# A change to a kernel

A Trainium2 kernel in raw Bass. Each change is traced through the code before it is run; then its result is given, and at the end why.

## The inputs

From the reference program:

~~~python
kernel_name = 'mk_xattn_ffn_d1_seqx_r8_817af8'
~~~

The reference program's inputs, by name, type and shape:

~~~text
x: float32 [8, 256, 128]
ctx_1024: float32 [8, 256, 128]
L0_xattn_Wi_w: float32 [8, 384]
L0_xattn_Wi_b: float32 [8]
L0_xattn_Wf_w: float32 [8, 384]
L0_xattn_Wf_b: float32 [8]
L0_xattn_gn_w: float32 [128]
L0_xattn_gn_b: float32 [128]
L0_ffn_router_w: float32 [128, 8]
L0_ffn_w1: float32 [8, 128, 128]
L0_ffn_w2: float32 [8, 128, 128]
L0_ffn_shared_gate_up: float32 [128, 256]
L0_ffn_shared_down: float32 [128, 128]
L0_ffn_shared_gate_w: float32 [128, 1]
~~~

## The kernel

This version passes the check below. Parts that the changes do not touch are left out, as marked.

~~~python
import numpy as np
from contextlib import ExitStack
import concourse.bass as bass
from concourse import mybir
B, S, D = 8, 256, 128
H, HD = 8, 16
E = 8
P = 128
C = 64
NT = B * S // P
TPB = S // P
NC = S // C
VW = HD + 1
HW = H * VW
BH = B * H
GRP = 4
NG = NT // GRP
HB = B // 2
HR = HB * H
EPS = 1e-5
NEG = -1e30
K_ID, K_BLK, K_TRI, K_IOTA, K_ONE, K_EPS, K_HALF = 0, 128, 136, 200, 208, 209, 210
K_MASK = K_HALF + 16
K_COLS = K_MASK + H * VW
def xattn_moe(nc, x_d, ctx_d, wi_d, wf_d, bi_d, bf_d, gnw_d, gnb_d, router_d, gate_d, w1_d, w2_d, gu_d,
              down_d, const_d, sel_d, m_scratch, out_d):
    f32, f16, u32 = mybir.dt.float32, mybir.dt.float16, mybir.dt.uint32
    ALU, ACT, AX = mybir.AluOpType, mybir.ActivationFunctionType, mybir.AxisListType
    ctx = ExitStack()
    with ctx:
        def sb(name, shape, dt=f32):
            return ctx.enter_context(nc.sbuf_tensor(name, shape, dt))
        def sem(name):
            return ctx.enter_context(nc.semaphore(name))
        const = sb("const", [P, K_COLS])
# ... lines 36 to 41 stand in the diff
        kT2 = sb("kT2", [P, 2, B * S], f16)
        v2 = sb("v2", [P, 2, NT, H, VW], f16)
        wg = sb("wg", [2 * H, 3 * D])
# ... lines 45 to 49 left out
        gnw = sb("gnw", [P, D])
        gnb = sb("gnb", [P, D])
        w1 = sb("w1", [P, E + 2, D])
        w12 = sb("w12", [P, 2, E + 2, D], f16)
        w2 = sb("w2", [P, E + 1, D])
        wr = sb("wr", [P, E + 1])
        wr2 = sb("wr2", [P, 2, E + 1], f16)
        st1 = sb("st1", [P, NT, 6])
        mv1 = sb("mv1", [P, NT, 2])
# ... lines 59 to 73 left out
        tok = sb("tok", [P, 10, B, H])
        T_G, T_EM, T_WQ, T_WK = 0, 2, 4, 6
        qblk = sb("qblk", [P, 2, 2, H, S], f16)
        mb = sb("mb", [P, 2, TPB, H, C])
        dd = sb("dd", [P, 2, TPB, H, C])
        ct = sb("ct", [P, 2, TPB, H, C])
        ct2 = sb("ct2", [P, 2, 2, TPB, H, C], f16)
        kw = sb("kw", [P, 2, 4, H, VW])
# ... lines 82 to 99 stand in the diff
        mv2 = sb("mv2", [P, TPB, 2])
        ve2 = sb("ve2", [P, TPB])
        rs2 = sb("rs2", [P, TPB])
        xn = sb("xn", [P, TPB, D])
        xnT2 = sb("xnT2", [P, 2, S], f16)
        lg = sb("lg", [P, TPB, E + 1])
        top = sb("top", [P, TPB, 8])
        tix = sb("tix", [P, TPB, 8], u32)
        lm = sb("lm", [P, TPB, E + 1])
# ... lines 109 to 115 stand in the diff
        hh = sb("hh", [P, 2, 2, S])
        up = sb("up", [P, S])
        hc = sb("hc", [P, 2, 2, S])
        yT = sb("yT", [P, S])
        ob = sb("ob", [P, 2, TPB, D])
        ident = const[:, K_ID:K_ID + P]
# ... lines 122 to 126 left out
        neghalf = const[:, K_HALF:K_HALF + 16]
        bank = [ctx.enter_context(nc.psum_tensor(f"bank{i}", [P, 512], f32)) for i in range(8)]
        pS = bank[0:2]
# ... lines 130 to 135 stand in the diff
        m_out, m_in, q_in, out_done = sem("m_out"), [sem("m_in0"), sem("m_in1")], \
            [sem("q_in0"), sem("q_in1")], [sem("out_done0"), sem("out_done1")]
        zeros_set, ones_set = sem("zeros_set"), sem("ones_set")
        var1_ready, rstd1_ready, q_ready = sem("var1_ready"), sem("rstd1_ready"), sem("q_ready")
        qT_done, kT_done, qT_hi, kT_hi, qT_lo, kT_lo = (sem(n) for n in (
            "qT_done", "kT_done", "qT_hi", "kT_hi", "qT_lo", "kT_lo"))
        qT_copied = sem("qT_copied")
        v_hi, v_lo = sem("v_hi"), sem("v_lo")
        wgT_done, wg_split = sem("wgT_done"), sem("wg_split")
        gates_done, gtok_ready, gateT_done = sem("gates_done"), sem("gtok_ready"), sem("gateT_done")
        abs_ready, ln_ready, act_chain = sem("abs_ready"), sem("ln_ready"), sem("act_chain")
        m_ready, negR_ready, md_ready, fac_ready = sem("m_ready"), sem("negR_ready"), sem("md_ready"), \
            sem("fac_ready")
        tokT_done, tok_ready = sem("tokT_done"), sem("tok_ready")
        w1_hi, w1_lo = sem("w1_hi"), sem("w1_lo")
        dve_chain, pool_chain = sem("dve_chain"), sem("pool_chain")
        expo0_ready = sem("expo0_ready")
        kw_ready, expo_ready, decay_ready, xg_ready = sem("kw_ready"), sem("expo_ready"), \
            sem("decay_ready"), sem("xg_ready")
# ... lines 155 to 161 stand in the diff
        xnT_done, xnT_hi, xnT_lo = sem("xnT_done"), sem("xnT_hi"), sem("xnT_lo")
        logits_done, lg_ready, lm_ready, ex_ready, comb_ready = sem("logits_done"), sem("lg_ready"), \
            sem("lm_ready"), sem("ex_ready"), sem("comb_ready")
        combT_done, cT_ready = sem("combT_done"), sem("cT_ready")
        hid_done, cb_done, silu_ready, hc_ready, down_done = sem("hid_done"), sem("cb_done"), \
            sem("silu_ready"), sem("hc_ready"), sem("down_done")
        yT_ready, back_done, ob_ready = sem("yT_ready"), sem("back_done"), \
            sem("ob_ready")
# ... lines 170 to 172 left out
        HSESS = E // 2 + 1
        block = ctx.enter_context(nc.Block())
        def store(sp, b):
            sp.wait_ge(ob_ready, b + 1)
            sp.dma_start(o_v[:, b * TPB:(b + 1) * TPB, :], ob[:, b % 2]).then_inc(out_done[b % 2], 16)
# ... lines 178 to 190 left out
        def ct_low(eng, k):
            return eng.tensor_tensor(
                ct2[:, k, 1].rearrange("p t h i -> p (t h i)"), ct[:, k].rearrange("p t h i -> p (t h i)"),
                ct2[:, k, 0].rearrange("p t h i -> p (t h i)"), ALU.subtract)
# ... lines 195 to 197 left out
        def _(sp):
            def tiles(g):
                a = g * GRP
                sp.dma_start(xs[:, a:a + GRP, :], x_v[:, a:a + GRP, :]).then_inc(x_in[g], 16)
                sp.dma_start(cx[:, a:a + GRP, :], c_v[:, a:a + GRP, :]).then_inc(ctx_in[g], 16)
# ... lines 203 to 211 left out
            sp.dma_start(gnw[:, :], gnw_d).then_inc(gn_in, 16)
# ... lines 213 to 220 left out
            def q_planes(b):
# ... lines 222 to 225 left out
                if b >= 2:
                    sp.wait_ge(scores_done, TPB * (b - 1))
# ... lines 228 to 262 left out
            for k in range(2):
                sp.wait_ge(out_done[k], 16 * (B // 2))
        @block.gpsimd
        def _(pool):
            G = nc.gpsimd
            G.memset(v2[:, 0, :, :, HD:VW], 1.0).then_inc(ones_set, 1)
            G.memset(v2[:, 1, :, :, HD:VW], 0.0).then_inc(ones_set, 1)
            G.memset(wk[:, :, :], 0.0).then_inc(ones_set, 1)
            G.memset(wq[:, 0:C], 0.0).then_inc(ones_set, 1)
            G.memset(ti[0:C, 0, :, :], 0.0).then_inc(ones_set, 1)
            G.memset(cT2[:, :], 0.0).then_inc(ones_set, 1)
            G.memset(qblk[:, 1].rearrange("p a h s -> p (a h s)").bitcast(f32), 0.0).then_inc(zeros_set, 1)
            pool.wait_ge(consts_in, 16)
            def inverse_root(g):
                pool.wait_ge(var1_ready, g + 1)
                s = slice(g * GRP, (g + 1) * GRP)
                G.tensor_tensor(rs1[:, s], ve1[:, s], neghalf[:, 0:GRP], ALU.pow).then_inc(rstd1_ready, 1)
# ... lines 280 to 286 stand in the diff
                    pool.wait_ge(ct_ready, TPB * (b - 1))
                if b == HB:
                    pool.wait_ge(tok_ready, 2)
                for t in range(TPB if b >= 1 else 1):
                    ins = mask_tile(G, b, t)
                ins.then_inc(pool_chain, 1)
            def exponent(b):
                k = b % 2
                pool.wait_ge(pool_chain, b + 1)
                pool.wait_ge(m_in[k], 32 * (b // 2 + 1))
# ... lines 297 to 308 stand in the diff
            def residual_bias(b):
                if b >= 2:
                    pool.wait_ge(x2_ready, b - 1)
# ... lines 312 to 323 stand in the diff
            values_low(0)
            inverse_root(3)
            pool.wait_ge(tok_ready, 1)
            masked_g(0)
            exponent(0)
            weighted_values(0)
            masked_g(1)
            exponent(1)
            weighted_values(1)
            pool.wait_ge(gn_in, 32)
            residual_bias(0)
            pool.wait_ge(w1_hi, 1)
            G.tensor_tensor(w12[:, 1], w1[:, :, :], w12[:, 0], ALU.subtract).then_inc(w1_lo, 1)
            for b in range(B):
# ... lines 338 to 362 stand in the diff
                A.copy(kT2[:, 0, s], CBANK[g][:, :]).then_inc(kT_hi, 1)
            def q_high(g):
                s = slice(g * GRP * P, (g + 1) * GRP * P)
                act.wait_ge(qT_done, g + 1)
                A.copy(qT2[:, 0, s], QBANK[g][:, :]).then_inc(qT_hi, 1)
                A.copy(qT[:, s], QBANK[g][:, :]).then_inc(qT_copied, 1)
            def softplus(hf):
                r = slice(hf * HR, (hf + 1) * HR)
                act.wait_ge(gatew_in, 64)
                act.wait_ge(gateT_done, hf + 1)
                A.activation(absf[r, :], bank[6][r, S:2 * S], ACT.Abs, bias=bf[r, :]).then_inc(abs_ready, 1)
                act.wait_ge(abs_ready, hf + 1)
                A.activation(ef[r, :], absf[r, :], ACT.Exp, scale=-1.0).then_inc(act_chain, 1)
                act.wait_ge(act_chain, hf + 1)
                A.activation(lf[r, :], ef[r, :], ACT.Ln, bias=one[r, :]).then_inc(ln_ready, 1)
            def factors(hf):
                r = slice(hf * HR, (hf + 1) * HR)
                act.wait_ge(negR_ready, hf + 1)
                for n in range(NC - 1):
                    A.activation(wk[r, n, 0:(n + 1) * C], gg[r, 0:(n + 1) * C], ACT.Exp,
                                 bias=negR[r, n:n + 1])
                    A.activation(wq[r, (n + 1) * C:(n + 2) * C], mm[r, (n + 1) * C:(n + 2) * C],
                                 ACT.Exp, bias=mm[r, (n + 1) * C - 1:(n + 1) * C], scale=-1.0)
                act.wait_ge(md_ready, hf + 1)
                A.activation(em[r, :], md[r, :], ACT.Exp, scale=-1.0).then_inc(fac_ready, 1)
            def decay(b):
# ... lines 389 to 391 left out
                f = dd[:, b % 2].rearrange("p t h i -> p (t h i)")
                A.activation(f, f, ACT.Exp).then_inc(decay_ready, 1)
            def ct_high(b):
                k = b % 2
                act.wait_ge(ct_ready, TPB * (b + 1))
                if b >= 2:
                    act.wait_ge(intra_done, TPB * (b - 1))
                A.copy(ct2[:, k, 0].rearrange("p t h i -> p (t h i)"),
# ... lines 400 to 406 stand in the diff
            def silu(b, s):
                n = HSESS * b + s
                act.wait_ge(hid_done, n + 1)
                if n >= 2:
                    act.wait_ge(hc_ready, n - 1)
                w = 2 * S if s < HSESS - 1 else S
                A.activation(hh[:, n % 2].rearrange("p e s -> p (e s)")[:, 0:w], pH[n % 2][:, 0:w],
                             ACT.Silu).then_inc(silu_ready, 1)
            ctx_high(0)
# ... lines 416 to 423 stand in the diff
            factors(0)
            act.wait_ge(ffn_in, 16 * 7)
            A.copy(w12[:, 0], w1[:, :, :]).then_inc(w1_hi, 1)
# ... lines 427 to 462 stand in the diff
            pe.wait_ge(consts_in, 16)
            def turn_ctx(g):
                pe.wait_ge(ctx_in[g], 16)
                for t in range(GRP):
                    ins = pe.transpose(CBANK[g][:, t * P:(t + 1) * P], cx[:, g * GRP + t], ident)
                ins.then_inc(kT_done, 1)
            def turn_q(g):
                pe.wait_ge(q_ready, g + 1)
                for t in range(GRP):
                    ins = pe.transpose(QBANK[g][:, t * P:(t + 1) * P], q[:, g * GRP + t, :], ident)
                ins.then_inc(qT_done, 1)
            def gates(g):
                pe.wait_ge(qT_lo, g + 1)
                pe.wait_ge(kT_lo, g + 1)
                for t in range(g * GRP, (g + 1) * GRP):
                    o = bank[4][:, t * 16:(t + 1) * 16]
                    s = slice(t * P, (t + 1) * P)
# ... lines 480 to 503 left out
            def scores(b, t):
                k = b % 2
                pe.wait_ge(q_in[k], 16 * H * (b // 2 + 1))
                if b >= 1:
                    pe.wait_ge(ct_ready, TPB * (b - 1) + t + 1)
                for i, (u, v) in enumerate(PAIR):
                    for half in range(2):
                        n = 2 * t + half
                        a = b * S + n * C
                        ins = pe.matmul(pS[t][half * C:(half + 1) * C, :], kT2[:, u, a:a + C],
                                        qblk[:, k, v, :, n * C:(n + 1) * C],
                                        start=(i == 0), stop=(i == 2))
                ins.then_inc(scores_done, 1)
            def states(b):
                k = b % 2
                pe.wait_ge(kw_ready, b + 1)
                if b >= 1:
                    pe.wait_ge(y_ready, b)
# ... lines 522 to 525 left out
            def intra(b, t):
                k = b % 2
                if t == 0:
                    pe.wait_ge(ct_lo, b + 1)
                    pe.wait_ge(v_lo, b * TPB // GRP + 1)
                    if b >= 1:
                        pe.wait_ge(y_ready, b)
                for h in range(H):
                    for i, (u, v) in enumerate(PAIR):
                        for half in range(2):
                            r = slice(half * C, (half + 1) * C)
                            ins = pe.matmul(pP[r, t * HW + h * VW:t * HW + (h + 1) * VW],
                                            ct2[r, k, u, t, h, :], v2[r, v, b * TPB + t, h, :],
                                            start=(i == 0), stop=(i == 2))
                ins.then_inc(intra_done, 1)
            def inter(b):
                k = b % 2
                pe.wait_ge(cst_ready, b + 1)
                for n in range(1, NC):
                    t, half = n // 2, n % 2
                    a = b * S + n * C
                    ins = pe.matmul(pC[half * C:(half + 1) * C, t * HW:(t + 1) * HW], qT[:, a:a + C],
                                    cst[:, k, n - 1].rearrange("p h v -> p (h v)"), start=True, stop=True)
# ... lines 549 to 571 stand in the diff
                if n >= 2:
                    pe.wait_ge(silu_ready, n - 1)
                    if (n - 2) % HSESS == HSESS - 1:
                        pe.wait_ge(hc_ready, n - 1)
                for j in range(2):
                    for i, (u, v) in enumerate(PAIR):
                        ins = pe.matmul(pH[n % 2][:, j * S:(j + 1) * S], w12[:, u, 2 * s + j], xnT2[:, v],
                                        start=(i == 0), stop=(i == 2))
                ins.then_inc(hid_done, 1)
            def weights(b, s):
# ... lines 582 to 588 stand in the diff
                                    start=True, stop=True)
                ins.then_inc(cb_done, 1)
            def down(b, s):
# ... lines 592 to 598 stand in the diff
                ins.then_inc(down_done, 1)
            def back(b):
                pe.wait_ge(yT_ready, b + 1)
                for t in range(TPB):
                    ins = pe.transpose(pY[:, t * P:(t + 1) * P], yT[:, t * P:(t + 1) * P], ident)
                ins.then_inc(back_done, 1)
# ... lines 605 to 608 left out
            for i in range(3):
                ins = pe.transpose(bank[5][:, i * 16:(i + 1) * 16], wg[:, i * D:(i + 1) * D],
                                   ident[0:2 * H, 0:2 * H])
# ... lines 612 to 620 left out
            scores(0, 0)
            scores(0, 1)
# ... lines 623 to 625 left out
            pe.wait_ge(qT_lo, 3)
            states(0)
# ... lines 628 to 671 stand in the diff
            V = nc.vector
            chain = [0]
            def step(ins):
                chain[0] += 1
                ins.then_inc(dve_chain, 1)
            def settle():
                dve.wait_ge(dve_chain, chain[0])
            def link(ins):
                step(ins)
                settle()
            def over(ap, n):
                m = ap.shape[1]
                return ap.rearrange("p (m o) -> p m o", o=1).to_broadcast([ap.shape[0], m, n])
            def stats(g):
                dve.wait_ge(x_in[g], 16)
                for t in range(g * GRP, (g + 1) * GRP):
# ... lines 688 to 693 left out
                V.tensor_scalar(ve1[:, s], mv1[:, s, 1], EPS, None, ALU.add).then_inc(var1_ready, 1)
            def low(g):
                s = slice(g * GRP * P, (g + 1) * GRP * P)
                dve.wait_ge(kT_hi, g + 1)
                V.tensor_tensor(kT2[:, 1, s], CBANK[g][:, :], kT2[:, 0, s], ALU.subtract).then_inc(kT_lo, 1)
# ... lines 699 to 709 left out
            def gate_rows(hf):
                r = slice(hf * HR, (hf + 1) * HR)
# ... lines 712 to 714 left out
                link(V.tensor_scalar(mf[r, :], gf, bf[r, :], 0.0, ALU.add, ALU.min))
                dve.wait_ge(ln_ready, hf + 1)
                link(V.tensor_tensor_scan(csum[r, :], mf[r, :], lf[r, :], 0.0, ALU.add, ALU.subtract))
                link(V.scalar_tensor_tensor(gg[r, :], gi, bi[r, :], csum[r, :], ALU.add, ALU.subtract))
# ... lines 719 to 721 left out
                V.tensor_scalar(negR[r, :], mm[r, C - 1::C], -1.0, None, ALU.mult).then_inc(negR_ready, 1)
                V.tensor_tensor(md[r, :], csum[r, :], mm[r, :], ALU.add).then_inc(md_ready, 1)
            def token_factors(hf):
                dve.wait_ge(tokT_done, hf + 1)
# ... lines 726 to 731 stand in the diff
            normalise(dve, 0)
            normalise(dve, 1)
            low(0)
            dve.wait_ge(wgT_done, 1)
            link(V.tensor_copy(wgT[:, :, :].rearrange("p i g -> p (i g)"), bank[5][:, 0:48]))
            step(V.tensor_copy(wgs[:, 0], wgT[:, 0]))
            link(V.tensor_tensor(wgs[:, 1], wgT[:, 1], wgT[:, 2], ALU.add))
            link(V.tensor_copy(wg2[:, 0], wgs[:, :, :]))
            V.tensor_tensor(wg2[:, 1], wgs[:, :, :], wg2[:, 0], ALU.subtract).then_inc(wg_split, 1)
# ... lines 741 to 747 left out
            normalise(dve, 3)
            token_factors(0)
# ... lines 750 to 770 stand in the diff
                    dve.wait_ge(inter_done, b - 1)
                V.tensor_tensor(cst[:, b % 2].rearrange("p n h v -> p n (h v)"),
# ... lines 773 to 819 stand in the diff
                settle()
                for t in range(TPB):
# ... lines 822 to 841 stand in the diff
                settle()
                V.tensor_tensor(lm[:, :, 0:E], lg[:, :, 0:E], over(top[:, :, 0], E), ALU.subtract)\
                    .then_inc(lm_ready, 1)
                for t in range(TPB):
                    step(V.max_index(tix[:, t], top[:, t], lg[:, t, 0:E]))
                settle()
                it = iota.rearrange("p (o e) -> p o e", o=1).to_broadcast([P, TPB, E])
                step(V.tensor_tensor(eq1[:, :, :], it, over(tix[:, :, 0], E), ALU.is_equal))
# ... lines 850 to 865 stand in the diff
                dve.wait_ge(silu_ready, n + 1)
                dve.wait_ge(cb_done, n + 1)
                if n >= 2:
                    dve.wait_ge(down_done, n - 1)
                if s < HSESS - 1:
                    V.tensor_tensor(hc[:, n % 2].rearrange("p e s -> p (e s)"), pB[:, :],
                                    hh[:, n % 2].rearrange("p e s -> p (e s)"), ALU.mult)\
                        .then_inc(hc_ready, 1)
# ... lines 874 to 925 stand in the diff
    c[:, K_ID:K_ID + P] = np.eye(P)
    c[p, K_BLK + p // HD] = 1
# ... lines 928 to 930 left out
    c[:, K_EPS] = EPS
    c[:, K_HALF:K_HALF + 16] = -0.5
    for h in range(H):
        c[h * HD:(h + 1) * HD, K_MASK + h * VW:K_MASK + (h + 1) * VW] = HD ** -0.5
# ... lines 935 to 950 left out
             ("gnw", _np.tile(a["L0_xattn_gn_w"], (P, 1))), ("gnb", _np.tile(a["L0_xattn_gn_b"], (P, 1))),
# ... lines 952 to 964 left out
~~~

## The check

Each version is built for the chip and then run in the instruction-level simulator with its race detector on. The run must end, and the outputs must be finite and agree with the reference within bounds. A version can fail by a data race, a semaphore race, a deadlock, NaN or inf, wrong values, a read of memory that it has not written, or a refusal by the build. The simulator fills memory that was never written with NaN and refuses most reads of bytes that still belong to an earlier tile.

## Change 1, to the kernel above

~~~diff
--- before.py
+++ after.py
@@ -36,6 +36,8 @@
         sel = sb("sel", [64, E + 1, P], f16)
         xs = sb("xs", [P, NT, D])
         cx = sb("cx", [P, NT, D])
+        vsum = sb("vsum", [P, NT * H])
+        vc = sb("vc", [P, NT, D])
         q = sb("q", [P, NT, D])
         qT = sb("qT", [P, B * S])
         qT2 = sb("qT2", [P, 2, B * S], f16)
@@ -82,18 +84,14 @@
         cst = sb("cst", [P, 2, NC - 1, H, VW])
         ti = sb("ti", [P, TPB, H, VW])
         y = sb("y", [P, TPB, H, VW])
-        ssum = sb("ssum", [P, TPB * H])
-        rr = sb("rr", [P, TPB * H])
-        r2 = sb("r2", [P, TPB * H])
-        mean = sb("mean", [P, TPB * H])
-        yc = sb("yc", [P, TPB * H, HD])
+        den = sb("den", [P, TPB, H])
+        den2 = sb("den2", [P, TPB, H])
         sq = sb("sq", [P, TPB * H, HD])
         vs = sb("vs", [P, TPB * H])
         ve = sb("ve", [P, TPB * H])
         rstd = sb("rstd", [P, TPB * H])
-        fac = sb("fac", [P, TPB * H])
+        yw = sb("yw", [P, TPB, D])
         yn = sb("yn", [P, TPB, D])
-        yw = sb("yw", [P, TPB, D])
         xg = sb("xg", [P, 2, TPB, D])
         x2 = sb("x2", [P, 2, TPB, D])
         st2 = sb("st2", [P, TPB, 6])
@@ -109,7 +107,7 @@
         ex = sb("ex", [P, TPB, E + 1])
         eq1 = sb("eq1", [P, TPB, E])
         eq2 = sb("eq2", [P, TPB, E])
-        den = sb("den", [P, TPB, 2])
+        sden = sb("sden", [P, TPB, 2])
         rden = sb("rden", [P, TPB, 2])
         comb = sb("comb", [P, TPB, E + 1])
         cT2 = sb("cT2", [64, S], f16)
@@ -130,6 +128,7 @@
         pP, pC, pY = bank[2], bank[3], bank[4]
         pH = bank[5:7]
         pB = bank[7]
+        pX = pS[1]
         consts_in, gatew_in, gn_in, ffn_in = sem("consts_in"), sem("gatew_in"), sem("gn_in"), sem("ffn_in")
         x_in = [sem(f"x_in{g}") for g in range(NG)]
         ctx_in = [sem(f"ctx_in{g}") for g in range(NG)]
@@ -155,7 +154,8 @@
         scores_done, ct_ready, ct_hi, ct_lo = sem("scores_done"), sem("ct_ready"), sem("ct_hi"), sem("ct_lo")
         state_done, cst_ready, intra_done, inter_done, y_ready = sem("state_done"), sem("cst_ready"), \
             sem("intra_done"), sem("inter_done"), sem("y_ready")
-        yc_ready, sq_ready, ve_ready, rstd_ready = sem("yc_ready"), sem("sq_ready"), sem("ve_ready"), \
+        vc_ready, back_copied, cT_hi = sem("vc_ready"), sem("back_copied"), sem("cT_hi")
+        yw_ready, sq_ready, ve_ready, rstd_ready = sem("yw_ready"), sem("sq_ready"), sem("ve_ready"), \
             sem("rstd_ready")
         x2_ready, ve2_ready, rs2_ready, xn_ready = sem("x2_ready"), sem("ve2_ready"), sem("rs2_ready"), \
             sem("xn_ready")
@@ -280,7 +280,7 @@
             def values_low(g):
                 pool.wait_ge(v_hi, g + 1)
                 a = slice(g * GRP, (g + 1) * GRP)
-                G.tensor_tensor(v2[:, 1, a, :, 0:HD], cx[:, a].rearrange("p t (h d) -> p t h d", h=H),
+                G.tensor_tensor(v2[:, 1, a, :, 0:HD], vc[:, a].rearrange("p t (h d) -> p t h d", h=H),
                                 v2[:, 0, a, :, 0:HD], ALU.subtract).then_inc(v_lo, 1)
             def masked_g(b):
                 if b >= 2:
@@ -297,12 +297,13 @@
                 minus_m(G, k, slice(0, TPB if b >= 1 else 1)).then_inc(expo_ready, 1)
             def weighted_values(b):
                 k = b % 2
+                pool.wait_ge(vc_ready, b * TPB // GRP + 1)
                 if b >= 2:
                     pool.wait_ge(state_done, b - 1)
                 for v in range(4):
                     a = b * TPB + (1 if v == 3 else 0)
                     G.tensor_tensor(
-                        kw[:, k, v, :, 0:HD], cx[:, a].rearrange("p (h d) -> p h d", h=H),
+                        kw[:, k, v, :, 0:HD], vc[:, a].rearrange("p (h d) -> p h d", h=H),
                         tok[:, T_WK + v, b, :].rearrange("p (h o) -> p h o", o=1).to_broadcast([P, H, HD]),
                         ALU.mult)
                 G.tensor_copy(kw[:, k, :, :, HD], tok[:, T_WK:T_WK + 4, b, :]).then_inc(kw_ready, 1)
@@ -312,12 +313,26 @@
                 for t in range(TPB):
                     ins = G.tensor_tensor(xg[:, b % 2, t], xs[:, b * TPB + t], gnb[:, :], ALU.add)
                 ins.then_inc(xg_ready, 1)
-            def low_half(b):
-                k = b % 2
-                pool.wait_ge(ct_hi, b + 1)
-                if b >= 2:
-                    pool.wait_ge(intra_done, TPB * (b - 1))
-                ct_low(G, k).then_inc(ct_lo, 1)
+            def times_weight(b):
+                pool.wait_ge(y_ready, b + 1)
+                if b >= 1:
+                    pool.wait_ge(x2_ready, b)
+                G.tensor_tensor(yw[:, :, :].rearrange("p t (h d) -> p t h d", h=H), y[:, :, :, 0:HD],
+                                gnw[:, :].rearrange("p (o h d) -> p o h d", o=1, h=H)
+                                .to_broadcast([P, TPB, H, HD]), ALU.mult).then_inc(yw_ready, 1)
+            def layer_norm(b):
+                pool.wait_ge(ve2_ready, b + 1)
+                G.tensor_tensor(rs2[:, :], ve2[:, :], neghalf[:, 0:TPB], ALU.pow).then_inc(rs2_ready, 1)
+                pool.wait_ge(rs2_ready, b + 1)
+                if b >= 1:
+                    pool.wait_ge(xnT_done, b)
+                for t in range(TPB):
+                    ins = G.tensor_scalar(xn[:, t], x2[:, b % 2, t], mv2[:, t, 0:1], rs2[:, t:t + 1],
+                                          ALU.subtract, ALU.mult)
+                ins.then_inc(xn_ready, 1)
+            def finish(b):
+                pool.wait_ge(back_copied, b + 1)
+                G.tensor_tensor(ob[:, b % 2], ob[:, b % 2], x2[:, b % 2], ALU.add).then_inc(ob_ready, 1)
             inverse_root(0)
             inverse_root(1)
             inverse_root(2)
@@ -338,25 +353,28 @@
                 if b + 2 < B:
                     masked_g(b + 2)
                     exponent(b + 2)
-                    weighted_values(b + 2)
+                times_weight(b)
                 if b + 1 < B:
                     residual_bias(b + 1)
+                if b >= 2:
+                    finish(b - 2)
                 pool.wait_ge(ve_ready, b + 1)
                 G.tensor_tensor(rstd[:, :], ve[:, :], neghalf, ALU.pow).then_inc(rstd_ready, 1)
-                if b + 1 < B:
-                    low_half(b + 1)
+                if b + 2 < B:
+                    weighted_values(b + 2)
+                layer_norm(b)
                 if b % 2 == 0 and b // 2 + 1 < NG:
                     values_low(b // 2 + 1)
-                pool.wait_ge(ve2_ready, b + 1)
-                G.tensor_tensor(rs2[:, :], ve2[:, :], neghalf[:, 0:TPB], ALU.pow).then_inc(rs2_ready, 1)
+            for b in range(B - 2, B):
+                finish(b)
         @block.scalar
         def _(act):
             A = nc.scalar
             A.preload_act_table_set("natural_log_exp_and_others")
             def values_high(g):
-                act.wait_ge(ctx_in[g], 16)
+                act.wait_ge(vc_ready, g + 1)
                 a = slice(g * GRP, (g + 1) * GRP)
-                A.copy(v2[:, 0, a, :, 0:HD], cx[:, a].rearrange("p t (h d) -> p t h d", h=H)).then_inc(v_hi, 1)
+                A.copy(v2[:, 0, a, :, 0:HD], vc[:, a].rearrange("p t (h d) -> p t h d", h=H)).then_inc(v_hi, 1)
             def ctx_high(g):
                 s = slice(g * GRP * P, (g + 1) * GRP * P)
                 act.wait_ge(kT_done, g + 1)
@@ -400,7 +418,7 @@
                        ct[:, k].rearrange("p t h i -> p (t h i)")).then_inc(ct_hi, 1)
             def xn_high(b):
                 act.wait_ge(xnT_done, b + 1)
-                A.copy(xnT2[:, 0], pB[:, 0:S]).then_inc(xnT_hi, 1)
+                A.copy(xnT2[:, 0], pX[:, 0:S]).then_inc(xnT_hi, 1)
             def router_exp(b):
                 act.wait_ge(lm_ready, b + 1)
                 A.activation(ex[:, :, :], lm[:, :, :], ACT.Exp).then_inc(ex_ready, 1)
@@ -416,8 +434,6 @@
             q_high(0)
             ctx_high(1)
             q_high(1)
-            act.wait_ge(ones_set, 6)
-            values_high(0)
             ctx_high(2)
             softplus(0)
             q_high(2)
@@ -427,36 +443,56 @@
             ctx_high(3)
             q_high(3)
             decay(0)
+            act.wait_ge(ones_set, 6)
+            values_high(0)
             ct_high(0)
             softplus(1)
+            def cT_high(b):
+                act.wait_ge(combT_done, b + 1)
+                A.copy(cT2[0:E + 1, :], pX[0:E + 1, S:2 * S]).then_inc(cT_hi, 1)
+            def experts_sum(b):
+                act.wait_ge(down_done, HSESS * (b + 1))
+                A.copy(yT[:, :], pY[:, 0:S]).then_inc(yT_ready, 1)
+            def back_copy(b):
+                act.wait_ge(back_done, b + 1)
+                if b >= 2:
+                    act.wait_ge(out_done[b % 2], 16 * (b // 2))
+                A.copy(ob[:, b % 2].rearrange("p t d -> p (t d)"), pY[:, 0:S]).then_inc(back_copied, 1)
             for b in range(B + 1):
-                if b >= 1:
-                    xn_high(b - 1)
+                f = b - 1
+                if f >= 0:
+                    xn_high(f)
+                if f >= 1:
+                    experts_sum(f - 1)
+                    A.preload_act_table_set("natural_log_exp_and_others")
+                if b < B:
+                    act.wait_ge(y_ready, b + 1)
+                    A.activation(sq[:, :, :], y[:, :, :, 0:HD].rearrange("p t h d -> p (t h) d"), ACT.Square)\
+                        .then_inc(sq_ready, 1)
                 if b + 1 < B:
                     decay(b + 1)
-                if b >= 1:
-                    router_exp(b - 1)
-                    A.preload_act_table_set("silu_and_others")
-                    silu(b - 1, 0)
-                    silu(b - 1, 1)
-                if b < B:
-                    act.wait_ge(yc_ready, b + 1)
-                    A.activation(sq[:, :, :], yc[:, :, :], ACT.Square).then_inc(sq_ready, 1)
                 if b == 0:
                     factors(1)
+                if f >= 0:
+                    router_exp(f)
+                    A.preload_act_table_set("silu_and_others")
+                if f >= 1:
+                    back_copy(f - 1)
+                if f >= 0:
+                    silu(f, 0)
+                    cT_high(f)
+                    silu(f, 1)
                 if b + 1 < B:
                     ct_high(b + 1)
-                if b >= 1:
-                    silu(b - 1, 2)
+                if f >= 0:
+                    silu(f, 2)
                 if b % 2 == 0 and b // 2 + 1 < NG:
                     values_high(b // 2 + 1)
-                if b >= 1:
-                    for s in range(3, HSESS):
-                        silu(b - 1, s)
-                    act.wait_ge(down_done, HSESS * b)
-                    A.copy(yT[:, :], pY[:, 0:S]).then_inc(yT_ready, 1)
-                if 1 <= b < B:
-                    A.preload_act_table_set("natural_log_exp_and_others")
+                if f >= 0:
+                    silu(f, 3)
+                    silu(f, 4)
+            experts_sum(B - 1)
+            back_copy(B - 1)
         @block.tensor
         def _(pe):
             PAIR = ((0, 0), (1, 0), (0, 1))
@@ -549,23 +585,22 @@
                 ins.then_inc(inter_done, 1)
             def xn_turn(b):
                 pe.wait_ge(xn_ready, b + 1)
-                if b >= 1:
-                    pe.wait_ge(hc_ready, HSESS * b)
+                pe.wait_ge(ct_ready, TPB * min(b + 2, B))
                 for t in range(TPB):
-                    ins = pe.transpose(pB[:, t * P:(t + 1) * P], xn[:, t], ident)
+                    ins = pe.transpose(pX[:, t * P:(t + 1) * P], xn[:, t], ident)
                 ins.then_inc(xnT_done, 1)
             def logits(b):
                 pe.wait_ge(xnT_lo, b + 1)
                 for t in range(TPB):
                     s = slice(t * P, (t + 1) * P)
                     for i, (u, v) in enumerate(PAIR):
-                        ins = pe.matmul(pB[:, S + t * (E + 1):S + (t + 1) * (E + 1)], xnT2[:, u, s], wr2[:, v],
+                        ins = pe.matmul(pX[:, S + t * (E + 1):S + (t + 1) * (E + 1)], xnT2[:, u, s], wr2[:, v],
                                         start=(i == 0), stop=(i == 2))
                 ins.then_inc(logits_done, 1)
             def comb_turn(b):
                 pe.wait_ge(comb_ready, b + 1)
                 for t in range(TPB):
-                    ins = pe.transpose(pB[0:E + 1, S + t * P:S + (t + 1) * P], comb[:, t], ident)
+                    ins = pe.transpose(pX[0:E + 1, S + t * P:S + (t + 1) * P], comb[:, t], ident)
                 ins.then_inc(combT_done, 1)
             def hidden(b, s):
                 n = HSESS * b + s
@@ -582,7 +617,7 @@
                 n = HSESS * b + s
                 if s == 0:
                     pe.wait_ge(cT_ready, b + 1)
-                else:
+                if n >= 1:
                     pe.wait_ge(hc_ready, n)
                 for j in range(2 if s < HSESS - 1 else 1):
                     ins = pe.matmul(pB[:, j * S:(j + 1) * S], sel[:, 2 * s + j], cT2[:, :],
@@ -592,7 +627,7 @@
                 n = HSESS * b + s
                 pe.wait_ge(hc_ready, n + 1)
                 if s == 0 and b >= 1:
-                    pe.wait_ge(ob_ready, b)
+                    pe.wait_ge(back_copied, b)
                 for j in range(2 if s < HSESS - 1 else 1):
                     e = 2 * s + j
                     ins = pe.matmul(pY[:, 0:S], w2[:, e], hc[:, n % 2, j], start=(e == 0), stop=(e == E))
@@ -628,44 +663,57 @@
             gates(2)
             gates(3).then_inc(gates_done, 1)
             turn_gates(1)
+            inter(0)
+            intra(0, 0)
+            intra(0, 1)
             for b in range(B + 1):
                 f = b - 1
                 ahead = b + 1 < B
-                if f >= 0:
-                    xn_turn(f)
-                if b < B:
-                    intra(b, 0)
-                if f >= 0:
-                    logits(f)
-                if f >= 1:
-                    back(f - 1)
-                if b < B:
-                    intra(b, 1)
-                    inter(b)
                 if b == 0:
                     turn_factors(1)
                 if b == 1:
                     pe.wait_ge(w1_lo, 1)
                     pe.wait_ge(tok_ready, 2)
                 if f >= 0:
+                    logits(f)
                     hidden(f, 0)
-                    comb_turn(f)
                     hidden(f, 1)
+                if f >= 1:
+                    back(f - 1)
                 if ahead:
                     scores(b + 1, 0)
-                    scores(b + 1, 1)
-                if f >= 0:
-                    weights(f, 0)
-                    hidden(f, 2)
+                if f >= 0:
+                    comb_turn(f)
                 if ahead:
                     states(b + 1)
                 if f >= 0:
-                    for s in range(HSESS):
-                        if s + 1 < HSESS:
-                            weights(f, s + 1)
-                        down(f, s)
-                        if s + 3 < HSESS:
-                            hidden(f, s + 3)
+                    weights(f, 0)
+                if ahead:
+                    scores(b + 1, 1)
+                if f >= 0:
+                    hidden(f, 2)
+                    weights(f, 1)
+                    down(f, 0)
+                    hidden(f, 3)
+                    weights(f, 2)
+                    down(f, 1)
+                    hidden(f, 4)
+                if ahead:
+                    inter(b + 1)
+                if f >= 0:
+                    weights(f, 3)
+                    down(f, 2)
+                if ahead:
+                    intra(b + 1, 0)
+                if f >= 0:
+                    weights(f, 4)
+                    down(f, 3)
+                if ahead:
+                    intra(b + 1, 1)
+                if b < B:
+                    xn_turn(b)
+                if f >= 0:
+                    down(f, 4)
             back(B - 1)
         @block.vector
         def _(dve):
@@ -726,6 +774,13 @@
                 V.tensor_copy(tok[:, :, hf * HB:(hf + 1) * HB].rearrange("p i b h -> p i (b h)"),
                               bank[7][:, 0:10 * HR].rearrange("p (i r) -> p i r", i=10)).then_inc(tok_ready, 1)
                 dve.wait_ge(tok_ready, hf + 1)
+            def centre(g):
+                dve.wait_ge(ctx_in[g], 16)
+                hs, a = slice(g * GRP * H, (g + 1) * GRP * H), slice(g * GRP, (g + 1) * GRP)
+                x = cx[:, a].rearrange("p t (h d) -> p (t h) d", h=H)
+                link(V.tensor_reduce(vsum[:, hs], x, AX.X, ALU.add))
+                V.scalar_tensor_tensor(vc[:, a].rearrange("p t (h d) -> p (t h) d", h=H), over(vsum[:, hs], HD),
+                                       -1.0 / HD, x, ALU.mult, ALU.add).then_inc(vc_ready, 1)
             V.memset(qblk[:, 0].rearrange("p a h s -> p (a h s)").bitcast(f32), 0.0).then_inc(zeros_set, 1)
             stats(0)
             stats(1)
@@ -750,21 +805,20 @@
             link(mask_tile(V, 0, 1))
             dve.wait_ge(m_in[0], 32)
             minus_m(V, 0, slice(1, 2)).then_inc(expo0_ready, 1)
+            centre(0)
             low(3)
+            centre(1)
             gate_tokens(1)
             dve.wait_ge(ffn_in, 16 * 7)
             link(V.tensor_copy(wr2[:, 0], wr[:, :]))
             link(V.tensor_tensor(wr2[:, 1], wr[:, :], wr2[:, 0], ALU.subtract))
-            def scores_decay(b):
+            def scores_decay(b, t):
                 k = b % 2
                 dve.wait_ge(decay_ready, b + 1)
-                if b >= 2:
-                    dve.wait_ge(ct_lo, b - 1)
-                for t in range(TPB):
-                    dve.wait_ge(scores_done, TPB * b + t + 1)
-                    V.scalar_tensor_tensor(ct[:, k, t].rearrange("p h i -> p (h i)"), pS[t][:, :],
-                                           HD ** -0.5, dd[:, k, t].rearrange("p h i -> p (h i)"),
-                                           ALU.mult, ALU.mult).then_inc(ct_ready, 1)
+                dve.wait_ge(scores_done, TPB * b + t + 1)
+                V.scalar_tensor_tensor(ct[:, k, t].rearrange("p h i -> p (h i)"), pS[t][:, :],
+                                       HD ** -0.5, dd[:, k, t].rearrange("p h i -> p (h i)"),
+                                       ALU.mult, ALU.mult).then_inc(ct_ready, 1)
             def states(b):
                 dve.wait_ge(state_done, b + 1)
                 if b >= 2:
@@ -773,47 +827,37 @@
                                 pC[:, 0:3 * HW].rearrange("p (n m) -> p n m", n=3),
                                 mask.rearrange("p (o m) -> p o m", o=1).to_broadcast([P, 3, HW]),
                                 ALU.mult).then_inc(cst_ready, 1)
-            def gather(b):
+            def sums(b):
                 dve.wait_ge(inter_done, b + 1)
                 step(V.tensor_tensor(ti[C:P, 0], pC[C:P, 0:HW].rearrange("p (h v) -> p h v", h=H),
                                      over(tok[C:P, T_WQ, b, :], VW), ALU.mult))
                 link(V.tensor_tensor(ti[:, 1], pC[:, HW:2 * HW].rearrange("p (h v) -> p h v", h=H),
                                      over(tok[:, T_WQ + 1, b, :], VW), ALU.mult))
+                dve.wait_ge(intra_done, TPB * (b + 1))
                 V.tensor_tensor(y[:, :].rearrange("p t h v -> p (t h v)"), pP[:, 0:2 * HW],
                                 ti[:, :].rearrange("p t h v -> p (t h v)"), ALU.add).then_inc(y_ready, 1)
                 dve.wait_ge(y_ready, b + 1)
-                yv = y[:, :].rearrange("p t h v -> p (t h) v")
-                step(V.tensor_reduce(mean[:, :], yv[:, :, 0:HD], AX.X, ALU.add))
-                for t in range(TPB):
-                    step(V.scalar_tensor_tensor(ssum[:, t * H:(t + 1) * H], y[:, t, :, HD], -1.0,
-                                                tok[:, T_EM + t, b, :], ALU.mult, ALU.max))
-                settle()
-                step(V.tensor_tensor(ssum[:, :].rearrange("p (t h) -> p t h", t=TPB), y[:, :, :, HD],
-                                     ssum[:, :].rearrange("p (t h) -> p t h", t=TPB), ALU.max))
-                link(V.tensor_scalar(mean[:, :], mean[:, :], 1.0 / HD, None, ALU.mult))
-                V.tensor_tensor(yc[:, :, :], yv[:, :, 0:HD], over(mean[:, :], HD), ALU.subtract)\
-                    .then_inc(yc_ready, 1)
-            def row_sums(b):
-                link(V.tensor_scalar(ssum[:, :], ssum[:, :], 1e-6, None, ALU.add))
-                link(V.reciprocal(rr[:, :], ssum[:, :]))
-                link(V.tensor_tensor(r2[:, :], rr[:, :], rr[:, :], ALU.mult))
+                link(V.scalar_tensor_tensor(den[:, :, :], y[:, :, :, HD], -1.0, tok[:, T_EM:T_EM + TPB, b, :],
+                                            ALU.mult, ALU.max))
+                link(V.tensor_tensor(den[:, :, :], y[:, :, :, HD], den[:, :, :], ALU.max))
+                link(V.tensor_scalar(den[:, :, :], den[:, :, :], 1e-6, None, ALU.add))
+                step(V.scalar_tensor_tensor(den2[:, :, :], den[:, :, :], EPS, den[:, :, :], ALU.mult, ALU.mult))
             def variance(b):
                 dve.wait_ge(sq_ready, b + 1)
                 link(V.tensor_reduce(vs[:, :], sq[:, :, :], AX.X, ALU.add))
-                link(V.scalar_tensor_tensor(ve[:, :], vs[:, :], 1.0 / HD, r2[:, :], ALU.mult, ALU.mult))
-                V.tensor_scalar(ve[:, :], ve[:, :], EPS, None, ALU.add).then_inc(ve_ready, 1)
+                V.scalar_tensor_tensor(ve[:, :], vs[:, :], 1.0 / HD, den2[:, :, :].rearrange("p t h -> p (t h)"),
+                                       ALU.mult, ALU.add).then_inc(ve_ready, 1)
             def group_norm(b):
                 k = b % 2
                 dve.wait_ge(rstd_ready, b + 1)
+                dve.wait_ge(yw_ready, b + 1)
                 dve.wait_ge(xg_ready, b + 1)
-                dve.wait_ge(yc_ready, b + 1)
-                link(V.tensor_tensor(fac[:, :], rstd[:, :], rr[:, :], ALU.mult))
-                link(V.tensor_tensor(yn[:, :, :].rearrange("p t (h d) -> p (t h) d", h=H), yc[:, :, :],
-                                     over(fac[:, :], HD), ALU.mult))
-                link(V.tensor_tensor(yw[:, :, :], yn[:, :, :],
-                                     gnw[:, :].rearrange("p (o d) -> p o d", o=1).to_broadcast([P, TPB, D]),
-                                     ALU.mult))
-                V.tensor_tensor(x2[:, k], yw[:, :, :], xg[:, k], ALU.add).then_inc(x2_ready, 1)
+                if b >= 2:
+                    dve.wait_ge(ob_ready, b - 1)
+                link(V.tensor_tensor(yn[:, :, :].rearrange("p t (h d) -> p (t h) d", h=H),
+                                     yw[:, :, :].rearrange("p t (h d) -> p (t h) d", h=H),
+                                     over(rstd[:, :], HD), ALU.mult))
+                V.tensor_tensor(x2[:, k], yn[:, :, :], xg[:, k], ALU.add).then_inc(x2_ready, 1)
                 dve.wait_ge(x2_ready, b + 1)
                 for t in range(TPB):
                     step(V.bn_stats(st2[:, t], x2[:, k, t]))
@@ -822,20 +866,12 @@
                     step(V.bn_aggr(mv2[:, t], st2[:, t]))
                 settle()
                 V.tensor_scalar(ve2[:, :], mv2[:, :, 1], EPS, None, ALU.add).then_inc(ve2_ready, 1)
-            def layer_norm(b):
-                dve.wait_ge(rs2_ready, b + 1)
-                if b >= 1:
-                    dve.wait_ge(xnT_done, b)
-                for t in range(TPB):
-                    ins = V.tensor_scalar(xn[:, t], x2[:, b % 2, t], mv2[:, t, 0:1], rs2[:, t:t + 1],
-                                          ALU.subtract, ALU.mult)
-                ins.then_inc(xn_ready, 1)
             def xn_low(b):
                 dve.wait_ge(xnT_hi, b + 1)
-                V.tensor_tensor(xnT2[:, 1], pB[:, 0:S], xnT2[:, 0], ALU.subtract).then_inc(xnT_lo, 1)
+                V.tensor_tensor(xnT2[:, 1], pX[:, 0:S], xnT2[:, 0], ALU.subtract).then_inc(xnT_lo, 1)
             def route(b):
                 dve.wait_ge(logits_done, b + 1)
-                link(V.tensor_copy(lg[:, :, :].rearrange("p t e -> p (t e)"), pB[:, S:S + TPB * (E + 1)]))
+                link(V.tensor_copy(lg[:, :, :].rearrange("p t e -> p (t e)"), pX[:, S:S + TPB * (E + 1)]))
                 for t in range(TPB):
                     step(V.max(top[:, t], lg[:, t, 0:E]))
                 step(V.tensor_scalar(lm[:, :, E], lg[:, :, E], -1.0, None, ALU.mult))
@@ -850,16 +886,15 @@
                 link(V.tensor_tensor(eq2[:, :, :], it, over(tix[:, :, 1], E), ALU.is_equal))
                 step(V.tensor_tensor(eq1[:, :, :], eq1[:, :, :], eq2[:, :, :], ALU.add))
                 dve.wait_ge(ex_ready, b + 1)
-                step(V.tensor_reduce(den[:, :, 0], ex[:, :, 0:E], AX.X, ALU.add))
-                link(V.tensor_scalar(den[:, :, 1], ex[:, :, E], 1.0, None, ALU.add))
+                step(V.tensor_reduce(sden[:, :, 0], ex[:, :, 0:E], AX.X, ALU.add))
+                link(V.tensor_scalar(sden[:, :, 1], ex[:, :, E], 1.0, None, ALU.add))
                 step(V.tensor_tensor(eq1[:, :, :], eq1[:, :, :], ex[:, :, 0:E], ALU.mult))
-                link(V.reciprocal(rden[:, :, :], den[:, :, :]))
+                link(V.reciprocal(rden[:, :, :], sden[:, :, :]))
                 V.tensor_tensor(comb[:, :, 0:E], eq1[:, :, :], over(rden[:, :, 0], E), ALU.mult)
                 V.tensor_copy(comb[:, :, E], rden[:, :, 1]).then_inc(comb_ready, 1)
-            def comb_pair(b):
-                dve.wait_ge(combT_done, b + 1)
-                link(V.tensor_copy(cT2[0:E + 1, :], pB[0:E + 1, S:2 * S]))
-                V.tensor_tensor(cT2[32:32 + E + 1, :], pB[0:E + 1, S:2 * S], cT2[0:E + 1, :], ALU.subtract)\
+            def cT_low(b):
+                dve.wait_ge(cT_hi, b + 1)
+                V.tensor_tensor(cT2[32:32 + E + 1, :], pX[0:E + 1, S:2 * S], cT2[0:E + 1, :], ALU.subtract)\
                     .then_inc(cT_ready, 1)
             def weigh(b, s):
                 n = HSESS * b + s
@@ -874,52 +909,51 @@
                 else:
                     link(V.tensor_tensor(up[:, :], pH[n % 2][:, S:2 * S], hh[:, n % 2, 0], ALU.mult))
                     V.tensor_tensor(hc[:, n % 2, 0], pB[:, 0:S], up[:, :], ALU.mult).then_inc(hc_ready, 1)
-            def finish(b):
-                dve.wait_ge(back_done, b + 1)
-                if b >= 2:
-                    dve.wait_ge(out_done[b % 2], 16 * (b // 2))
-                V.tensor_tensor(ob[:, b % 2].rearrange("p t d -> p (t d)"), pY[:, 0:S],
-                                x2[:, b % 2].rearrange("p t d -> p (t d)"), ALU.add).then_inc(ob_ready, 1)
-            scores_decay(0)
-            dve.wait_ge(ct_hi, 1)
-            ct_low(V, 0).then_inc(ct_lo, 1)
+            def low_half(b):
+                dve.wait_ge(ct_hi, b + 1)
+                if b >= 2:
+                    dve.wait_ge(intra_done, TPB * (b - 1))
+                ct_low(V, b % 2).then_inc(ct_lo, 1)
+            for t in range(TPB):
+                scores_decay(0, t)
+            low_half(0)
             states(0)
             gate_rows(1)
             for b in range(B + 1):
                 f = b - 1
+                ahead = b + 1 < B
                 if f >= 0:
                     xn_low(f)
-                if f >= 1:
-                    finish(f - 1)
+                if b < B:
+                    sums(b)
                 if f >= 0:
                     route(f)
                 if b < B:
-                    gather(b)
-                if f >= 0:
-                    comb_pair(f)
-                if b < B:
-                    row_sums(b)
                     variance(b)
+                if f >= 0:
+                    cT_low(f)
                 if b == 0:
                     token_factors(1)
-                if b + 1 < B:
-                    scores_decay(b + 1)
+                if ahead:
+                    scores_decay(b + 1, 0)
                 if f >= 0:
                     weigh(f, 0)
-                if b + 1 < B:
+                if ahead:
+                    scores_decay(b + 1, 1)
                     states(b + 1)
                 if f >= 0:
                     weigh(f, 1)
                 if b < B:
                     group_norm(b)
+                if ahead:
+                    low_half(b + 1)
                 if f >= 0:
                     weigh(f, 2)
-                if b < B:
-                    layer_norm(b)
+                if b % 2 == 1 and b // 2 + 2 < NG:
+                    centre(b // 2 + 2)
                 if f >= 0:
                     weigh(f, 3)
                     weigh(f, 4)
-            finish(B - 1)
 def constants():
     c = np.zeros((P, K_COLS), np.float32)
     p = np.arange(P)
~~~

### Trace

1. The hunks, in diff order.
   - Buffers: adds `vsum`, `vc`. `ssum, rr, r2, mean, yc, fac` go; `den` becomes [P, TPB, H], `den2` is new, and the softmax pair becomes `sden`.
   - PSUM: `pX = pS[1]` (bank 1) takes the transposed xn, logits and comb that were in `pB` (bank 7).
   - Semaphores: `yc_ready` goes; `vc_ready`, `back_copied`, `cT_hi`, `yw_ready` come.
   - Pool: `values_low` and `weighted_values` read `vc`; `times_weight`, `layer_norm`, `finish` arrive; `low_half` leaves; the loop is reordered.
   - ACT: `values_high` waits `vc_ready`, and its first call moves from before `ctx_high(2)` to after `decay(0)`. `cT_high`, `experts_sum`, `back_copy` are new.
   - PE: waits of `xn_turn`, `weights`, `down` change; the loop is reordered.
   - DVE: `centre` is new, first called after the `minus_m` line; `gather` becomes `sums`; the loop is reordered.

2. Is the algebra sound? `vc` is each head of `cx` minus its mean, from `over(vsum, HD) * (-1.0/HD) + x`. Intra and inter are linear in the values, so the first HD columns of `y` have zero mean. `ve = vs/HD + EPS*den*den`, and y·ve^-0.5 equals (y/den)/sqrt(var/den² + EPS), what `fac` gave. The ones column in `v2` and column HD of `kw` still come from ones and `tok`. The formula holds.

3. Bank 1: can `scores(b+1, 1)` overwrite live data? At b=1, f=0, PE issues `comb_turn(0)`, `scores(2,0)`, `states(2)`, `weights(0,0)`, then `scores(2,1)`. `weights(0,0)` waits `cT_ready` 1, which `cT_low` raises after its read of `pX`, itself after `cT_hi`. In return, `xn_turn(1)` waits `ct_ready` ≥ 2·3 = 6, so ct of batch 2 is out of the bank. Matmuls complete in program order by the Trainium skill's TensorE page, so bank 1 is ordered.

4. Bank 4 (`pY`): `experts_sum` waits `down_done` 5(b+1), `back` waits `yT_ready`, `back_copy` waits `back_done`, and `down(b,0)` waits `back_copied` b. That ring is closed.

5. `mv2` and `x2` are now read by Pool's `layer_norm(b)`. Can `group_norm(b+1)` overwrite `mv2` early? DVE passes `xn_low(b)` first, which needs `xnT_hi`, hence `xnT_done`, hence `xn_ready` of the same b. For `x2`, `group_norm(b)` waits `ob_ready` b-1, raised by `finish(b-2)`. Both are ordered.

6. `y`: `sums(b)` rewrites it after `variance(b-1)` waited `sq_ready` b and `group_norm(b-1)` waited `yw_ready` b. Both foreign readers are finished.

7. The new chain for values in the prologue. Pool's printed order, left untouched between two hunks, is `inverse_root(0)`, `inverse_root(1)`, `inverse_root(2)`, `values_low(0)`, `inverse_root(3)`, `pool.wait_ge(tok_ready, 1)`, `masked_g(0)`, `exponent(0)`. `values_low(0)` begins with `pool.wait_ge(v_hi, g + 1)`, so Pool stops until `v_hi` is 1. Until then `rstd1_ready` stands at 3 and `expo_ready` at 0.

8. Who raises `v_hi` to 1? Only `values_high(0)` on ACT. Before the change it stood between `q_high(1)` and `ctx_high(2)` and needed only `ctx_in[0]` and `ones_set`. After the change ACT reaches it after `ctx_high(2)`, `softplus(0)`, `q_high(2)`, `factors(0)`, the `w12` copy, `ctx_high(3)`, `q_high(3)`, `decay(0)`. It then waits `vc_ready` 1.

9. Can ACT pass `q_high(3)`? It waits `qT_done` 4, raised by `turn_q(3)`, which waits `q_ready` 4. The fourth q group comes from `normalise(dve, 3)`. The body of `normalise` is left out, but group 3's `rs1[:, 12:16]` is written by `inverse_root(3)` alone, and that instruction is the fourth increment of `rstd1_ready`. Normalising q by that root cannot precede it. `inverse_root(3)` is behind `values_low(0)` on Pool.

10. Is there an escape through `vc_ready`? `centre(0)` on DVE is issued after `normalise(dve, 3)`, `token_factors(0)`, `link(mask_tile(V, 0, 1))` and `dve.wait_ge(m_in[0], 32)`. DVE is itself held at `normalise(dve, 3)`, so `vc_ready` stays 0. Even if ACT got past `q_high(3)`, `values_high(0)` would wait on a DVE held by Pool.

11. The ring in numbers: Pool waits `v_hi` ≥ 1 (value 0); ACT stops at `qT_done` ≥ 4 (value 3); PE at `q_ready` ≥ 4 (value 3); DVE needs `rstd1_ready` 4 (value 3), whose fourth increment sits behind Pool's wait. Queues are served in program order and a waiting instruction holds what follows, so no schedule breaks it. `decay(0)`, likely gated by `exponent(0)` in lines left out, would be a further ring on the same two engines.

12. The remaining loop waits look consistent: `centre(2)` at b=1 precedes `weighted_values(4)` at Pool's b=2, and `centre(3)` at b=3 precedes `weighted_values(6)` at b=4. `finish(b-2)` needs `back_copy(b-2)`, which precedes any need for `rstd` of b. Nothing there is reached, since the main loop never starts on Pool, ACT, PE or DVE.

13. Weighing: the steady-state buffers and banks close, and no earlier race or bad read appeared in the prologue. The cycle through `values_low(0)` before `inverse_root(3)` is certain on every schedule and lies before the first batch. The forecast is a deadlock; the one unseen piece is the body of `normalise`, whose dependence on `inverse_root(3)` follows from the printed writer of `rs1`.

Verdict before the run: it deadlocks (chance of passing: 4 in 100).

### Result

The version deadlocked.

~~~text
DeadlockException: Deadlock detected!
simulate(): machine quiescent with 24 timeline(s) still parked — deadlock:
  core 0 I-116: parked on SemWait { wait: SyncWait { sync_type: semaphore, id: 154, ant_name: Some("decay_ready"), wait_mode: sem_ge_imm, wait_value: Some(1), wait_reg: None }, receive_overhead_ns: 0 }
  core 0 I-231: parked on SemWait { wait: SyncWait { sync_type: semaphore, id: 131, ant_name: Some("v_hi"), wait_mode: sem_ge_imm, wait_value: Some(1), wait_reg: None }, receive_overhead_ns: 35 }
  core 0 I-2744: parked on SemWait { wait: SyncWait { sync_type: semaphore, id: 122, ant_name: Some("rstd1_ready"), wait_mode: sem_ge_imm, wait_value: Some(4), wait_reg: None }, receive_overhead_ns: 7 }
[cut]
~~~

## Trying a fix

Steps 7 to 11 found it: I-231 is `values_low(0)` parked on `v_hi` ≥ 1, and I-2744 waits for `rstd1_ready` 4 behind it. `values_low(0)` must follow `inverse_root(3)` and, as `decay(0)` likely needs it, `exponent(0)`, yet precede the first `times_weight`.

~~~diff
--- before.py
+++ after.py
@@ -337,5 +337,4 @@
             inverse_root(1)
             inverse_root(2)
-            values_low(0)
             inverse_root(3)
             pool.wait_ge(tok_ready, 1)
@@ -343,4 +342,5 @@
             exponent(0)
             weighted_values(0)
+            values_low(0)
             masked_g(1)
             exponent(1)
~~~

Pool now raises `rstd1_ready` 4, `expo_ready` 1 and `kw_ready` 1 before it needs `v_hi`. ACT can then reach `values_high(0)`, and `centre(0)` waits for nothing from `values_low(0)`. `v_lo` still rises before `times_weight(0)` waits on `y_ready`. The main loop runs on Pool, ACT, PE and DVE for the first time; its printed waits close. The remaining risk is the left-out Sync order of mask loads against stores, since `finish(b - 2)` now follows `exponent(b + 2)` on Pool. Chance of passing: 77 in 100.

The patched version passed the check.

The pass confirms that moving `values_low(0)` behind `weighted_values(0)` breaks the ring and that no second fault shows in the simulator; the patched version was not run on a chip. It cures the fault and keeps the whole change. The order is later than the ring needs: `values_low(0)` now also follows `weighted_values(0)`. That `decay(0)` needs `exponent(0)` remains a guess at left-out lines, as does the forecast's Sync order.

## Why change 1 failed

The deciding rule comes from the code: a wait on an engine's stream holds the instructions written after it. In the passing kernel the same Pool order was safe, because `values_high(0)` stood before `ctx_high(2)` and, in its printed lines, waited only for `ctx_in[0]` and `ones_set`. A chip would hang too (not run): the Trainium skill's page on debugging hangs names an unsatisfiable set of semaphore waits as a cause.

The trace in hindsight. The forecast was right, and by the real cause; steps 7 to 10 decided it. Step 3 is false in one detail: "`comb_turn(0)`, `scores(2,0)`, `states(2)`" reverses the code, where `scores(b + 1, 0)` precedes `comb_turn(f)`; the bank 1 conclusion is unaffected, since `scores(2,1)` still follows `weights(0,0)`. Step 9 rested on the left-out body of `normalise`; the parked wait on `rstd1_ready`, though its engine is not named, bears it out. Step 11's places for ACT and PE and its `decay(0)` ring rest on unseen output and left-out lines, so they stay likely. The parked `decay_ready` wait agrees with `decay(0)` not having completed. The pass of the patched version agrees with step 12's reading that the main loop's waits close.

To carry over. When a producer is moved later on one engine and given a new wait, as `values_high(0)` was, check every consumer of its semaphore on other engines for what is queued behind that consumer, and whether the producer's new prerequisites need it.
